# A change to a kernel

A Trainium2 kernel in raw Bass. Each change is traced through the code before it is run; then its result is given, and at the end why.

## The inputs

From the reference program:

~~~python
kernel_name = 'mk_prb_d2_jaxref_r4_91a37f'
~~~

The reference program's inputs, by name, type and shape:

~~~text
L0_attn_x: float32 [1, 4096, 256]
L0_attn_Wq: float32 [1024, 256]
L0_attn_Wk: float32 [1024, 256]
L0_attn_Wv: float32 [1024, 256]
L0_attn_Wo: float32 [256, 1024]
L0_attn_Wg: float32 [16, 256]
L0_attn_Wb: float32 [16, 256]
L0_attn_cq_w: float32 [1024, 1, 4]
L0_attn_cq_b: float32 [1024]
L0_attn_ck_w: float32 [1024, 1, 4]
L0_attn_ck_b: float32 [1024]
L0_attn_cv_w: float32 [1024, 1, 4]
L0_attn_cv_b: float32 [1024]
L0_ffn_router_w: float32 [16, 256]
L0_ffn_router_bias: float32 [16]
L0_ffn_up_proj: float32 [16, 256, 128]
L0_ffn_gate_proj: float32 [16, 256, 128]
L0_ffn_down_proj: float32 [16, 128, 256]
L0_ffn_sh_gate: float32 [256, 256]
L0_ffn_sh_up: float32 [256, 256]
L0_ffn_sh_down: float32 [256, 256]
L1_attn_Wq: float32 [256, 256]
L1_attn_bq: float32 [256]
L1_attn_Wk: float32 [256, 256]
L1_attn_bk: float32 [256]
L1_attn_Wv: float32 [256, 256]
L1_attn_bv: float32 [256]
L1_attn_Wo: float32 [256, 256]
L1_attn_bo: float32 [256]
L1_ffn_router_prob: float32 [4, 512, 4]
L1_ffn_norm_w: float32 [256]
L1_ffn_norm_b: float32 [256]
L1_ffn_q_w: float32 [256, 256]
L1_ffn_q_b: float32 [256]
L1_ffn_k_w: float32 [256, 256]
L1_ffn_k_b: float32 [256]
L1_ffn_v_w: float32 [256, 256]
L1_ffn_v_b: float32 [256]
L1_ffn_o_w: float32 [256, 256]
L1_ffn_o_b: float32 [256]
~~~

## The kernel

This version passes the check below. Parts that the changes do not touch are left out, as marked.

~~~python
from contextlib import ExitStack
import numpy as np
import concourse.bass as bass
from concourse import mybir
F32 = mybir.dt.float32
F16 = mybir.dt.float16
U32 = mybir.dt.uint32
ALU = mybir.AluOpType
ACT = mybir.ActivationFunctionType
AX = mybir.AxisListType
P = 128
T = 4096
D = 256
KC = D // P
NT = T // P
BLK = 512
NB = T // BLK
H0, KD = 16, 64
NPAIR = H0 * KD // P
C = 64
NCH = T // C
CPB = BLK // C
# ... lines 23 to 28 left out
HF = 8
DF = D // HF
# ... lines 31 to 35 left out
def shape_constants():
# ... lines 37 to 61 left out
    at = 0
    for name, a in parts.items():
        CONST_COLS[name] = (at, at + a.shape[1])
        at += a.shape[1]
    return np.ascontiguousarray(np.concatenate(list(parts.values()), 1).astype(np.float32))
# ... lines 67 to 71 left out
def wait_apart(eng, g, *waits):
    values = [eng.to_reg(value) for _, value in waits]
    eng.wait_ge(g.const_in, 16)
    for (sem, _), value in zip(waits, values):
        eng.wait_ge(sem, value)
def phase_norm_router(nc, g, ctx):
    def sb(name, shape, dt=F32):
        return ctx.enter_context(nc.sbuf_tensor(name, shape, dt))
    def ps(name, shape):
        return ctx.enter_context(nc.psum_tensor(name, shape, F32))
    sems = []
    def sem(name):
        sems.append(ctx.enter_context(nc.semaphore(name)))
        return sems[-1]
    G = BLK // P
# ... lines 87 to 131 left out
    def _(sp):
# ... lines 133 to 142 left out
        sp.wait_ge(cts_d, NB)
# ... lines 144 to 152 left out
    def _(dve):
# ... lines 154 to 163 left out
        def normalise(i):
            dve.wait_ge(rstd_d, i + 1)
            dve.wait_ge(xt_d, i * G)
            for r in range(G):
                v.tensor_scalar(xn[:, r, :], x_all[:, bass.ds(i * G + r, 1), :].rearrange("p a d -> p (a d)"),
                                mean_var[:, r, 0:1], rstd[:, r:r + 1], ALU.subtract, ALU.mult).then_inc(xn_d, 1)
# ... lines 170 to 173 left out
        def route(i):
# ... lines 175 to 186 left out
            v.reciprocal(share[:], total[:]).then_inc(wt_d, 1)
            dve.wait_ge(wt_d, i * 5 + 3)
            v.tensor_scalar(weight[:, :, 0], share[:], 0.5, None, ALU.mult).then_inc(wt_d, 1)
            dve.wait_ge(wt_d, i * 5 + 4)
            v.tensor_tensor(weight[:, :, 1], weight[:, :, 0], gap_e[:], ALU.mult).then_inc(wt_d, 1)
            dve.wait_ge(wt_d, i * 5 + 5)
            for r in range(G):
                v.tensor_scalar(first[:, r, :], g.c("iota"), top_f[:, r, 0:1], weight[:, r, 0:1],
                                ALU.is_equal, ALU.mult).then_inc(first_d, 1)
            dve.wait_ge(ct_d, i)
            for r in range(G):
                v.tensor_scalar(both[:, r, :], g.c("iota"), top_f[:, r, 1:2], weight[:, r, 1:2],
                                ALU.is_equal, ALU.mult).then_inc(first_d, 1)
# ... lines 200 to 203 left out
        with dve.Fori(0, NB - 1) as i:
# ... lines 205 to 208 left out
        add_bias(NB - 1)
        route(NB - 1)
        zg, zb = z_gates[:, :, 0:NPAIR], z_gates[:, :, NPAIR:]
        dve.wait_ge(z_d, NB)
        v.scalar_tensor_tensor(z_abs[:], zg, -1.0, zg, ALU.mult, ALU.max).then_inc(tail_v, 1)
# ... lines 214 to 218 left out
        v.reciprocal(g.beta[:], b_exp[:]).then_inc(tail_v, 1)
# ... lines 220 to 224 left out
    def _(pool):
        po = nc.gpsimd
        po.memset(g.minus_half[:], -0.5).then_inc(eps_d, 1)
        with pool.Fori(0, NB) as i:
# ... lines 229 to 233 left out
            po.tensor_copy(g.xn_t[:, :, bass.ds(i * BLK, BLK)].rearrange("p c (r t) -> p c r t", r=G),
                           xn_t[:].rearrange("p r c t -> p c r t")).then_inc(kept_d, 1)
    @block.scalar
    def _(act):
        a = nc.scalar
        def stage(i):
            act.wait_ge(lin_d, i)
            act.wait_ge(kept_d, i)
            for r in range(G):
                act.wait_ge(xt_d, i * G + (r + 1))
                a.activation(xn_t[:, r], p_xt[r][:, 0:D].rearrange("p (c t) -> p c t", c=KC), ACT.Copy).then_inc(stage_d, 1)
            act.wait_ge(lin_d, i + 1)
            a.activation(z_gates[:, bass.ds(i * CPB, CPB), :], p_gates[:, 0:CPB * 2 * NPAIR].rearrange("p (c n) -> p c n", c=CPB),
                         ACT.Copy).then_inc(z_d, 1)
# ... lines 248 to 250 left out
        def combine(i):
            act.wait_ge(ct_d, i + 1)
            a.activation(combine_t[:, bass.ds(i * BLK, BLK)], p_combine[0:NE, :], ACT.Copy).then_inc(cts_d, 1)
        stage(0)
        with act.Fori(0, NB - 1) as i:
# ... lines 256 to 258 left out
        exponential(NB - 1)
        combine(NB - 1)
# ... lines 261 to 266 left out
    def _(pe):
# ... lines 268 to 270 left out
        def products(i):
# ... lines 272 to 279 left out
            for r in range(G):
# ... lines 281 to 283 left out
                for q in range(P // C):
                    at = (r * (P // C) + q) * 2 * NPAIR
                    for h in range(2):
                        for c in range(KC):
                            last = te.matmul(p_gates[h * C:(h + 1) * C, at:at + 2 * NPAIR], xn_t[:, r, c, q * C:(q + 1) * C],
# ... lines 289 to 297 left out
        with pe.Fori(0, NB - 1) as i:
            products(i + 1)
            combine(i)
        combine(NB - 1)
# ... lines 302 to 307 left out
def phase_projections(nc, g, ctx):
    def sb(name, shape, dt=F32):
        return ctx.enter_context(nc.sbuf_tensor(name, shape, dt))
    def ps(name):
        return ctx.enter_context(nc.psum_tensor(name, [P, 512], F32))
    sems = []
    def sem(name):
        sems.append(ctx.enter_context(nc.semaphore(name)))
        return sems[-1]
# ... lines 317 to 322 left out
    raw = sb("raw", [P, RING, HALO + BLK])
    tails = sb("tails", [P, PROJ, HALO])
    conv = sb("conv", [P, RING, BLK])
# ... lines 326 to 328 left out
    square = sb("square", [P, 2, BLK])
    norm = sb("norm", [P, NPAIR, BLK])
# ... lines 331 to 341 left out
    def done(b, j):
        return b * PROJ + (j + 1)
    def blocks(engine, one):
        one(0)
        with engine.Fori(0, NB - 1) as i:
            one(i + 1)
    @block.sync
    def _(sp):
        sp.dma_start(conv_w[:], g.given["conv_w"][:, :, :, :]).then_inc(conv_in, 16)
        sp.dma_start(conv_b[:], g.given["conv_b"][:, :, :]).then_inc(conv_in, 16)
        def one(b):
            for n, name in enumerate("kqv"):
                if n == KEYS:
                    sp.wait_ge(key_d, b * NPAIR + NPAIR)
                else:
                    sp.wait_ge(done_d, done(b, (n + 1) * NPAIR - 1))
# ... lines 358 to 360 left out
        for n in range(3):
            sp.wait_ge(stored[n], 16 * NB)
    @block.tensor
    def _(pe):
        te = nc.tensor
        pe.wait_ge(g.proj_in, 16 * 3)
        def one(b):
            for j in range(PROJ):
                n, p = divmod(j, NPAIR)
                pe.wait_ge(raw_d, reused(b, j))
                for c in range(KC):
                    last = te.matmul(p_proj[j % RING][:], g.proj_w_sb[:, n, c, p * P:(p + 1) * P], g.xn_t[:, c, bass.ds(b * BLK, BLK)],
# ... lines 373 to 381 left out
    def _(act):
        a = nc.scalar
        act.wait_ge(scaled, 2)
        def one(b):
            for j in range(PROJ):
                n, p = divmod(j, NPAIR)
# ... lines 388 to 391 left out
                a.activation(raw[:, j % RING, HALO:], p_proj[j % RING][:], ACT.Copy).then_inc(raw_d, 1)
                if SQUARE_AT <= j < NPAIR + SQUARE_AT:
                    k = j - SQUARE_AT
                    act.wait_ge(norm_d, b * NPAIR + (k - 1) if k >= 2 else b * NPAIR)
                    act.wait_ge(done_d, done(b, k))
# ... lines 397 to 404 left out
    def _(dve):
        v = nc.vector
        dve.wait_ge(conv_in, 32)
        v.tensor_scalar(conv_w[:, QUERIES], conv_w[:, QUERIES], KD ** -0.5, None, ALU.mult).then_inc(scaled, 1)
        v.tensor_scalar(conv_b[:, QUERIES], conv_b[:, QUERIES], KD ** -0.5, None, ALU.mult).then_inc(scaled, 1)
        dve.wait_ge(scaled, 2)
        def one(b):
            for j in range(PROJ):
                n, p = divmod(j, NPAIR)
# ... lines 414 to 416 left out
                dve.wait_ge(raw_d, done(b, j))
                for tap in range(HALO):
                    if tap:
                        dve.wait_ge(conv_d, (b * PROJ + j) * (HALO - 1) + tap)
                    rows, cols = conv[:, j % RING, :], raw[:, j % RING, tap:tap + BLK]
                    w = conv_w[:, n, p, tap:tap + 1]
                    if tap < HALO - 1:
                        v.scalar_tensor_tensor(rows, cols, w, rows, ALU.mult, ALU.add).then_inc(conv_d, 1)
                    else:
                        chunks = "p (c t) -> p c t"
                        v.scalar_tensor_tensor(qkv[:, n, :, p, :], cols.rearrange(chunks, t=C), w, rows.rearrange(chunks, t=C),
                                               ALU.mult, ALU.add).then_inc(done_d, 1)
# ... lines 429 to 435 left out
    def _(pool):
        po = nc.gpsimd
        po.memset(tails[:], 0.0).then_inc(cleared, 1)
        pool.wait_ge(cleared, 1)
        def one(b):
            for j in range(PROJ):
                wait_apart(pool, g, (tail_d, b * PROJ + j), (done_d, reused(b, j)))
                po.tensor_copy(raw[:, j % RING, 0:HALO], tails[:, j, :]).then_inc(halo_d, 1)
                wait_apart(pool, g, (raw_d, done(b, j)), (halo_d, b * PROJ + (j + 1)))
                po.tensor_copy(tails[:, j, :], raw[:, j % RING, BLK:]).then_inc(tail_d, 1)
                for k in range(2 * (j - INVERT_AT), min(2 * (j - INVERT_AT) + 2, NPAIR)) if j >= INVERT_AT else ():
                    pool.wait_ge(rec_d, b + 1)
                    po.tensor_tensor(qkv[:, KEYS, :, k, :], qkv[:, KEYS, :, k, :], norm[:, k, :].rearrange("p (c t) -> p c t", t=C),
                                     ALU.mult).then_inc(key_d, 1)
        blocks(pool, one)
def phase_delta_experts(nc, g, ctx):
    def sb(name, shape, dt=F32):
        return ctx.enter_context(nc.sbuf_tensor(name, shape, dt))
    def ps(name, shape=None):
        return ctx.enter_context(nc.psum_tensor(name, shape or [P, NPAIR, C], F32))
    sems = []
    def sem(name):
        sems.append(ctx.enter_context(nc.semaphore("d_" + name)))
        return sems[-1]
    W = [P, NPAIR, C]
# ... lines 461 to 474 left out
    inv = sb("inv", W)
# ... lines 476 to 500 left out
    res_d, ress_d, w_d, u_d, udec_d, o_d, ocp_d = (sem(s) for s in ("res", "ress", "w", "u", "udec", "o", "ocp"))
# ... lines 502 to 506 left out
    def heads():
        for p in range(NPAIR):
            for h in range(2):
                yield p, slice(h * C, (h + 1) * C)
# ... lines 511 to 514 left out
    class Counts:
        def __init__(self, eng, m, loads, group, q):
# ... lines 517 to 519 left out
            self.older = None if q is None else keep(m - 1)
            self.level = [keep(m * NL + n) for n in range(NL + 1)]
            self.loads = keep(loads * (16 * LOADS))
            self.pairs = None if q is None else keep(group * (STEPS // 2) + q // 2)
            self.paired = None if q is None else keep(group * (STEPS // 2) + q // 2 + 1)
# ... lines 525 to 533 left out
    def work_at(at):
        at, c = divmod(at, KC)
        if at < 2:
            return at, 0, c
        if at == 3 * UNITS - 1:
            return 2, UNITS - 1, c
        u, part = divmod(at + 1, 3)
        return part, u - (part == 2), c
    def unit_at(at, after):
        at -= after * KC
        part, u, c = work_at(at) if at >= 0 else (None, None, None)
# ... lines 545 to 552 left out
    def _(sp):
# ... lines 554 to 568 left out
        def group(i, last):
            each_step = NE // SHARES // STEPS
            for q in range(STEPS):
# ... lines 572 to 576 left out
                sp.wait_ge(o_d, i * STEPS + (q + 1))
# ... lines 578 to 582 left out
    def _(pe):
# ... lines 584 to 591 left out
        def of(buffer, r=None):
            if r is None:
                return lambda p, hs: buffer[hs, p, :]
            return lambda p, hs: buffer[hs, r, p, :]
        def experts(i, at):
            part, u, c = work_at(at)
# ... lines 598 to 614 left out
        def one(n, r, prepare, through):
# ... lines 616 to 624 left out
            def level_b(k):
                if prepare:
                    wait_apart(pe, g, (rows_d, n.now), (inv1_d, n.now), (up_d, n.level[k - 1]), (step_d, n.level[k]))
                    if k < NL:
                        for p, hs in heads():
                            last = te.matmul(p_low[hs, p, :], inv[hs, p, :], step[hs, p, :], start=False, stop=k == NL - 1, skip_group_check=True)
# ... lines 631 to 633 left out
                if prepare:
                    each(p_up, of(step), of(inv)).then_inc(upmm_d, 1)
# ... lines 636 to 657 left out
            if through:
# ... lines 659 to 662 left out
                last.then_inc(o_d, 1)
# ... lines 664 to 668 left out
            if prepare:
                wait_apart(pe, g, (att_d, n.now), (inv1_d, n.now))
                for p, hs in heads():
                    last = te.matmul(p_low[hs, p, :], inv[hs, p, :], g.c("eye_c")[hs, :], start=p == 0, stop=False, skip_group_check=True)
# ... lines 673 to 689 left out
    def _(act):
        a = nc.scalar
        act.wait_ge(cleared, 3)
        def one(n, r, prepare, through):
# ... lines 694 to 698 left out
            def after(at):
                u = unit_at(at, 0)
                if u is not None:
# ... lines 702 to 704 left out
            def copy_low(k):
                if prepare:
                    act.wait_ge(lowmm_d, n.level[k + 1])
                    a.activation(inv_low[:], p_low[:], ACT.Copy).then_inc(lowc_d, 1)
# ... lines 709 to 722 left out
            if through:
                act.wait_ge(res_d, n.last)
                a.activation(resid[:], p_a[:], ACT.Copy).then_inc(ress_d, 1)
# ... lines 726 to 728 left out
            if prepare:
# ... lines 730 to 732 left out
                a.activation(k_row[:, r], p_up[:], ACT.Copy).then_inc(rows_d, 1)
            fill(1)
            if through:
                act.wait_ge(proj_d, n.pairs)
                act.wait_ge(o_d, n.last)
                a.activation(o_t[:, s], p_a[:], ACT.Copy).then_inc(ocp_d, 1)
# ... lines 739 to 748 left out
            if through and s == 1:
                act.wait_ge(proj_d, n.paired)
                a.activation(g.attn_tok[:, bass.ds(n.group * (STEPS // 2) + n.q // 2, 1), :].rearrange("p a d -> p (a d)"),
                             p_b[:].rearrange("p n t -> p (n t)")[:, 0:D], ACT.Copy).then_inc(tok_d, 1)
            fill(1)
            if n.q == STEPS - 1:
                act.wait_ge(down_d, n.group * UNITS + UNITS)
                a.activation(g.xn_t[:, :, bass.ds(n.group * SUB, SUB)], p_out[:], ACT.Copy).then_inc(acc_d, 1)
        chunks(act, one)
    @block.vector
    def _(dve):
# ... lines 760 to 762 left out
        def one(n, r, prepare, through):
# ... lines 764 to 768 left out
            def after(at):
                u = unit_at(at, 1)
                if u is not None:
                    h = act_h[:, u % 2, :]
                    dve.wait_ge(tanh_d, n.group * UNITS + (u + 1))
                    v.scalar_tensor_tensor(h, h, 1.0, p_gu[u % 2][:, 0, :], ALU.add, ALU.mult).then_inc(silu_d, 1)
                    dve.wait_ge(silu_d, n.group * UNITS + (u + 1))
                    v.tensor_tensor(h, h, p_gu[u % 2][:, 1, :], ALU.mult).then_inc(glu_d, 1)
            if prepare:
# ... lines 778 to 785 left out
                v.scalar_tensor_tensor(k_g[:, r], k_t[:, r], -1.0, grow[:, r, :, 0:C], ALU.mult, ALU.mult).then_inc(kg_d, 1)
            fill(1)
            if prepare:
                dve.wait_ge(kk_d, n.now)
                dve.wait_ge(relb_d, n.now)
                v.tensor_tensor(upper[:], p_half[:], upper[:], ALU.mult).then_inc(upper_d, 1)
            fill(2)
            if prepare:
                if through:
                    dve.wait_ge(o_d, n.older)
                dve.wait_ge(rel_d, n.now)
                dve.wait_ge(qk_d, n.now)
                v.tensor_tensor(qk[:, r], p_low[:], rel[:, r, :, 1:], ALU.mult).then_inc(att_d, 1)
            fill(1)
            if through:
                dve.wait_ge(udec_d, n.older)
                dve.wait_ge(w_d, n.last)
                v.tensor_tensor(u[:], p_b[:], per_pair(g.beta, n.m - 1), ALU.mult).then_inc(u_d, 1)
# ... lines 804 to 812 left out
            for k in range(1, NL + 1):
                if prepare:
                    dve.wait_ge(half_d, n.level[k])
                    v.tensor_tensor(step[:], p_half[:], over_pairs(masks[:, k - 1, :]), ALU.mult).then_inc(step_d, 1)
                fill(2)
                if prepare:
# ... lines 819 to 825 left out
                    v.tensor_tensor(inv[:] if k < NL else inv_fin[:, r], inv[:], p_up[:], ALU.add).then_inc(up_d, 1)
# ... lines 827 to 830 left out
    def _(pool):
        po = nc.gpsimd
# ... lines 833 to 836 left out
        def one(n, r, prepare, through):
# ... lines 838 to 842 left out
            def after(at):
                i = n.group
                u = unit_at(at, 1)
                if u is not None:
# ... lines 847 to 851 left out
                    po.tensor_tensor(hidden[:, u % 2, :], act_h[:, u % 2, :], share[:, u // SHARES % 2, u % SHARES, :] if u < NE else half[:],
                                     ALU.mult).then_inc(hid_d, 1)
            if through:
                pool.wait_ge(state_d, n.last)
                po.tensor_tensor(state_dec[:], state[:], spread(grow[:, s, :, C:C + 1], W), ALU.mult).then_inc(sdec_d, 1)
            if prepare:
                pool.wait_ge(half_d, n.level[0])
                pool.wait_ge(rel_d, n.now)
                po.tensor_tensor(upper[:], rel[:, r, :, 0:C], per_pair(g.beta, n.m), ALU.mult).then_inc(relb_d, 1)
            fill(1)
            if prepare:
                pool.wait_ge(up_d, n.level[0])
                pool.wait_ge(upper_d, n.now)
                po.tensor_tensor(inv[:], upper[:], over_pairs(g.c("couples")), ALU.mult).then_inc(off_d, 1)
                pool.wait_ge(off_d, n.now)
                po.tensor_tensor(inv[:], over_pairs(g.c("eye_c")), inv[:], ALU.subtract).then_inc(inv1_d, 1)
            fill(2)
            fill(2)
            if through:
                pool.wait_ge(u_d, n.last)
                po.tensor_tensor(u_dec[:], u[:], spread(rel[:, s, :, C:C + 1], W), ALU.mult).then_inc(udec_d, 1)
            fill(1)
            if prepare:
                pool.wait_ge(grow_d, n.now)
                pool.wait_ge(qk_d, n.now)
                po.tensor_tensor(q_t[:, r], q_t[:, r], grow[:, r, :, 1:], ALU.mult).then_inc(qg_d, 1)
            fill(PLACES - 6)
        chunks(pool, one)
def phase_second_norm(nc, g, ctx):
    def sb(name, shape, dt=F32):
        return ctx.enter_context(nc.sbuf_tensor(name, shape, dt))
    def ps(name):
        return ctx.enter_context(nc.psum_tensor(name, [P, 512], F32))
    sems = []
    def sem(name):
        sems.append(ctx.enter_context(nc.semaphore("s_" + name)))
        return sems[-1]
# ... lines 889 to 921 left out
    zeros = sb("zeros", [P, BLK], F16)
# ... lines 923 to 928 left out
        sem(n) for n in ("moe", "tok", "half", "x1", "st1", "mv1", "ve1", "rs1", "xn1", "st2", "mv2", "ve2", "rs2", "z"))
    xnt_d, xns_d, zt_d, zs_d, kv_d, q_d, qk_d, v_d = (sem(n) for n in ("xnt", "xns", "zt", "zs", "kv", "q", "qk", "v"))
    kpre_d, vone_d, kmin_d, kexp_d, kf_d, sum_d, acc_d, qmin_d, qmax_d, qexp_d, qf_d = (
        sem(n) for n in ("kpre", "vone", "kmin", "kexp", "kf", "sum", "acc", "qmin", "qmax", "qexp", "qf"))
# ... lines 933 to 954 left out
    def _(sp):
# ... lines 956 to 964 left out
        def one(a, b):
            if a is not None:
                sp.wait_ge(half_d, a.free)
                sp.dma_start(x_in[:, a.r, :], g.given["x"][bass.ds(a.t * P, P), :]).then_inc(x_d[a.r], 16)
            if b is not None:
# ... lines 970 to 983 left out
    def _(pool):
        po = nc.gpsimd
# ... lines 986 to 988 left out
        def one(a, b):
# ... lines 990 to 995 left out
            if a is not None:
# ... lines 997 to 1003 left out
            if b is not None:
# ... lines 1005 to 1013 left out
    def _(pe):
        te = nc.tensor
        pe.wait_ge(w_in, 16 * LOADS)
        def one(a, b):
            if a is not None:
# ... lines 1019 to 1023 left out
            if b is None:
# ... lines 1025 to 1064 left out
    def _(act):
        a_ = nc.scalar
        act.wait_ge(ready, READY)
        def one(a, b):
            if b is None:
# ... lines 1070 to 1073 left out
            a_.activation(xn1_t[:, r], p_xn[:, 0:D].rearrange("p (c t) -> p c t", c=KC), ACT.Copy).then_inc(xns_d, 1)
# ... lines 1075 to 1090 left out
            a_.activation(qk_parts[:, r, 0], qk_f[:, r], ACT.Copy).then_inc(hi_d, 1)
            act.wait_ge(rest_d, t + 1)
            a_.activation(qk_parts[:, r, 1], qk_rest[:, r], ACT.Copy).then_inc(lo_d, 1)
        steps(act, one)
    @block.vector
    def _(dve):
# ... lines 1097 to 1100 left out
        for n in range(2):
            for c in range(KC):
                for e in range(EX):
                    v.tensor_scalar(norm_t[:, n, c, e * TILES:(e + 1) * TILES], spread(keep[:, c, e:e + 1], [P, TILES]),
                                    norm_wb[:, c, n:n + 1], None, ALU.mult).then_inc(ready, 1)
        v.tensor_scalar(qk_b[:], qk_b[:], QK_SCALE, None, ALU.mult).then_inc(ready, 1)
        v.memset(g.kv_sum[:], 0.0).then_inc(acc_d, 1)
        def one(a, b):
# ... lines 1109 to 1115 left out
                v.tensor_tensor(x1[:, r, :], x1[:, r, :], g.attn_tok[:, bass.ds(t, 1), :].rearrange("p a d -> p (a d)"), ALU.add).then_inc(x1_d, 1)
                wait_apart(dve, g, (x1_d, t + 1))
                v.bn_stats(stats[:, r, 0, :], x1[:, r, :]).then_inc(st1_d, 1)
                wait_apart(dve, g, (st1_d, t + 1))
                v.bn_aggr(mean_var[:, r, 0, :], stats[:, r, 0, :]).then_inc(mv1_d, 1)
            def normed():
                t, r = a.t, a.r
                dve.wait_ge(xnt_d, a.free)
                dve.wait_ge(rs1_d, t + 1)
                v.tensor_scalar(xn1[:, r, :], x1[:, r, :], mean_var[:, r, 0, 0:1], rstd[:, r, 0:1], ALU.subtract, ALU.mult).then_inc(xn1_d, 1)
                wait_apart(dve, g, (xn1_d, t + 1))
                v.bn_stats(stats[:, r, 1, :], xn1[:, r, :]).then_inc(st2_d, 1)
                wait_apart(dve, g, (st2_d, t + 1))
                v.bn_aggr(mean_var[:, r, 1, :], stats[:, r, 1, :]).then_inc(mv2_d, 1)
            def nested():
                t, r = a.t, a.r
                dve.wait_ge(zt_d, a.free)
                dve.wait_ge(rs2_d, t + 1)
                v.tensor_scalar(z[:, r, :], xn1[:, r, :], mean_var[:, r, 1, 0:1], rstd[:, r, 1:2], ALU.subtract, ALU.mult).then_inc(z_d, 1)
            def keys_values():
                t, r = b.t, b.r
                dve.wait_ge(sum_d, b.free)
                dve.wait_ge(kf_d, b.free)
                dve.wait_ge(kv_d, t + 1)
                v.tensor_tensor(k_pre[:, r, :], p_kv[:, 0:D], kv_b[:, 0:D], ALU.add).then_inc(kpre_d, 1)
                v.tensor_tensor(v_ones[:, r, :, 0:P], p_kv[:, D:].rearrange("p (c t) -> p c t", c=KC),
                                kv_b[:, D:].rearrange("p (c t) -> p c t", c=KC), ALU.add).then_inc(vone_d, 1)
                dve.wait_ge(kpre_d, t + 1)
                v.tensor_scalar(k_min[:, r, :], k_pre[:, r, :], 0.0, None, ALU.min).then_inc(kmin_d, 1)
            def queries():
                t, r = b.t, b.r
                dve.wait_ge(qf_d, b.free)
                dve.wait_ge(q_d, t + 1)
                for c in range(KC):
                    v.tensor_scalar(q_min[:, r, c, :], p_q[:, c * P:(c + 1) * P], q_b[:, c:c + 1], 0.0, ALU.add, ALU.min).then_inc(qmin_d, 1)
                    v.tensor_scalar(q_max[:, r, c, :], p_q[:, c * P:(c + 1) * P], q_b[:, c:c + 1], 0.0, ALU.add, ALU.max).then_inc(qmax_d, 1)
                dve.wait_ge(kexp_d, t + 1)
                v.scalar_tensor_tensor(k_feat[:, r, :], k_pre[:, r, :], 0.0, k_min[:, r, :], ALU.max, ALU.add).then_inc(kf_d, 1)
            def sums():
                t = b.t
                dve.wait_ge(v_d, t + 1)
                v.tensor_tensor(g.v_one[:, bass.ds(t, 1), :, 0:3:2, :].rearrange("p a n h d -> p (a n) h d"),
                                p_v[:, 0:D].rearrange("p (n h d) -> p n h d", h=2, d=DF), v_b[:].rearrange("p (n h d) -> p n h d", h=2, d=DF),
                                ALU.add).then_inc(vout_d, 1)
                dve.wait_ge(acc_d, t + 1)
                dve.wait_ge(sum_d, t + 1)
                v.tensor_tensor(g.kv_sum[:].rearrange("p c n -> p (c n)"), g.kv_sum[:].rearrange("p c n -> p (c n)"),
                                p_sum[:, 0:KC * (P + 1)], ALU.add).then_inc(acc_d, 1)
            if a is not None:
                residual()
            if b is not None:
                keys_values()
            if a is not None:
                normed()
            if b is not None:
                queries()
            if a is not None:
                nested()
            if b is not None:
                sums()
        steps(dve, one)
def phase_attention(nc, g, ctx):
    def sb(name, shape, dt=F32):
        return ctx.enter_context(nc.sbuf_tensor(name, shape, dt))
    sems = []
    def sem(name):
        sems.append(ctx.enter_context(nc.semaphore("a_" + name)))
        return sems[-1]
    HP = HF // 2
    NKT = T // P
    KB = T // BLK
    SUB = BLK // P
# ... lines 1188 to 1197 stand in the diff
    FINAL_AT = (20, 22, 24, 26)
    DENS_AT, DENR_AT = (1, 4), 17
    NUMS_AT = (3, 7)
    keys = sb("keys", [P, HF, T], F16)
    queries = sb("queries", [P, HP, 2, BLK], F16)
    eye_h = sb("eye_h", [P, P], F16)
    prob = sb("prob", [P, 2, 2, BLK])
    part_max = sb("part_max", [P, 2 * SUB, KB])
    row_max = sb("row_max", [P, 2 * SUB])
# ... lines 1207 to 1212 stand in the diff
    ks_block = sb("ks_block", [P, KC, P])
    den = sb("den", [P, KC, BLK])
    lin = sb("lin", [P, KC, BLK])
    lin_o = sb("lin_o", [P, KC, D])
    nest_o = sb("nest_o", [P, KC, D])
    nest_ob = sb("nest_ob", [P, KC, NB, D])
    bias = sb("bias", [P, D])
    nest_b = sb("nest_b", [P, D])
    bias_b = sb("bias_b", [P, NB, D])
    base = sb("base_block", [P, SUB, D])
    out = sb("out_tile", [P, SUB, D])
    p_s = [ctx.enter_context(nc.psum_tensor(f"p_s{n}", [P, 2, BLK], F32)) for n in range(2)]
    p_m = [ctx.enter_context(nc.psum_tensor(f"p_m{n}", [P, BLK], F32)) for n in range(2)]
    p_o = ctx.enter_context(nc.psum_tensor("p_o", [P, BLK], F32))
    p_f = ctx.enter_context(nc.psum_tensor("p_f", [P, BLK], F32))
    w_in, cleared, ready = sem("w_in"), sem("cleared"), sem("ready")
    keys_in = [sem(f"keys_in{n}") for n in range(HP)]
# ... lines 1230 to 1236 stand in the diff
    READY = 3 * NB + sum(D >> (b * EX // NB) < D for b in range(NB)) + 2 * KC
    g.used_sems = sems
    def place(h):
        return h // (HF // KC), (h % (HF // KC)) * DF
    def blocks(engine, one):
        one(0, None)
# ... lines 1243 to 1249 stand in the diff
    block = ctx.enter_context(nc.Block())
    @block.sync
    def _(sp):
        def load_queries(b, p):
            for hh in range(2):
                c, at = place(2 * p + hh)
                for n, part in enumerate((0, 0, 1)):
                    sp.dma_start(queries[n * DF:(n + 1) * DF, p, hh, :],
                                 g.parts_d[part * 2 * KC + c, at:at + DF, bass.ds(b * BLK, BLK)]).then_inc(q_in[p], 16)
        for p in range(HP):
            load_queries(0, p)
            for h in (2 * p, 2 * p + 1):
                c, at = place(h)
                for n, part in enumerate((0, 1, 0)):
                    sp.dma_start(keys[n * DF:(n + 1) * DF, h, :], g.parts_d[part * 2 * KC + KC + c, at:at + DF, 0:T]).then_inc(keys_in[p], 16)
            if p == 0:
                for dst, src in ((lin_o[:], g.given["lin_o_t"].rearrange("(c p) n -> p c n", p=P)),
                                 (nest_o[:], g.given["nest_o_t"].rearrange("(c p) n -> p c n", p=P)),
                                 (bias[:], g.given["lin_o_b"].partition_broadcast(P)), (nest_b[:], g.given["nest_o_b"].partition_broadcast(P))):
                    sp.dma_start(dst, src).then_inc(w_in, 16)
        def store(b):
            sp.wait_ge(out_d, b * SUB + SUB)
            sp.dma_start(g.out[bass.ds(b * BLK, BLK), :].rearrange("(s p) d -> p s d", p=P), out[:]).then_inc(out_out, 16)
        def one(b, before):
            sp.wait_ge(nums_d, b * KC)
            sp.dma_start(lin_q[:], g.lin_q_d[:, :, bass.ds(b * BLK, BLK)].rearrange("c p t -> p c t")).then_inc(lq_in, 16)
            for p in range(HP):
                sp.wait_ge(s_d, (b * HP + p + 1) * NKT)
                load_queries(b + 1, p)
                if p == 0:
                    if before is not None:
                        store(before)
                    sp.wait_ge(out_d, b * SUB)
                    sp.dma_start(base[:], g.base_d[bass.ds(b * BLK, BLK), :].rearrange("(s p) d -> p s d", p=P)).then_inc(base_in, 16)
        blocks(sp, one)
        store(NB - 1)
        sp.wait_ge(out_out, 16 * NB)
    @block.gpsimd
    def _(pool):
        po = nc.gpsimd
        po.tensor_copy(eye_h[:], g.c("eye")).then_inc(cleared, 1)
        po.memset(nest_ob[:], 0.0).then_inc(cleared, 1)
        pool.wait_ge(cleared, 2)
        po.memset(keys[ROW:KR, :, :], MAX_ROW).then_inc(cleared, 1)
        pool.wait_ge(w_in, 64)
        pool.wait_ge(cleared, 3)
        keep = g.c("keep").rearrange("p (c e) -> p c e", c=KC)
        for b in range(NB):
            e = b * EX // NB
            m = D >> e
            for c in range(KC):
                po.tensor_scalar(nest_ob[:, c, b, 0:m], nest_o[:, c, 0:m], keep[:, c, e:e + 1], None, ALU.mult).then_inc(ready, 1)
            po.tensor_tensor(bias_b[:, b, 0:m], bias[:, 0:m], nest_b[:, 0:m], ALU.add).then_inc(ready, 1)
            if m < D:
                po.tensor_copy(bias_b[:, b, m:], bias[:, m:]).then_inc(ready, 1)
        for c in range(KC):
            po.tensor_tensor(kv_block[:, c, :], g.kv_sum[:, c, 0:P], g.c("head_block"), ALU.mult).then_inc(ready, 1)
            po.tensor_scalar(ks_block[:, c, :], g.c("head_block"), g.kv_sum[:, c, P:], None, ALU.mult).then_inc(ready, 1)
        pool.wait_ge(ready, READY)
        def normalise(n, p):
# ... lines 1310 to 1317 stand in the diff
                    if before is not None:
                        normalise(before * HP + (HP - 1), HP - 1)
                    pool.wait_ge(attn_d, b * HF)
                    pool.wait_ge(base_in, b * 16 + 16)
                    po.tensor_tensor(base[:], base[:], spread(bias_b[:, bass.ds(b, 1), :], [P, SUB, D]), ALU.add).then_inc(bb_d, 1)
                    pool.wait_ge(bb_d, b + 1)
                    pool.wait_ge(fin_d, b * SUB)
                else:
                    normalise(b * HP + (p - 1), p - 1)
        blocks(pool, one)
        normalise(NB * HP - 1, HP - 1)
    @block.tensor
    def _(pe):
        te = nc.tensor
        def max_product(n, p, k):
            hh, sub, kb = max_step(k)
            pe.wait_ge(red_d, n * NMAX + (k - 1) if k >= 2 else n * NMAX)
            te.matmul(p_m[k % 2][:], queries[0:ROW, p, hh, sub * P:(sub + 1) * P], keys[0:ROW, 2 * p + hh, kb * BLK:(kb + 1) * BLK],
                      start=True, stop=True).then_inc(mm_d, 1)
        def max_rows(n):
            wait_apart(pe, g, (neg_d, n + 1))
            for hh in range(2):
                for sub in range(SUB):
                    last = te.matmul(p_m[hh][ROW:KR, sub * P:(sub + 1) * P], neg_max[:, hh * SUB + sub:hh * SUB + sub + 1], eye_h[:],
                                     start=True, stop=True)
            last.then_inc(row_d, 1)
        def values(n, p, j, hh):
# ... lines 1345 to 1350 stand in the diff
            if hh == 1:
                product.then_inc(pv_d, 1)
        def final(b, s):
            if s == 0:
                pe.wait_ge(lin_d, b * KC + KC)
                pe.wait_ge(attn_d, b * HF + HF)
            pe.wait_ge(out_d, b * SUB + s)
            for c in range(KC):
                te.matmul(p_f[:, 0:D], lin[:, c, s * P:(s + 1) * P], lin_o[:, c, :], start=c == 0, stop=False)
            for c in range(KC):
                last = te.matmul(p_f[:, 0:D], attn[:, c, s * P:(s + 1) * P], nest_ob[:, c, bass.ds(b, 1), :].rearrange("p a d -> p (a d)"),
                                 start=False, stop=c == KC - 1)
            last.then_inc(fin_d, 1)
        pe.wait_ge(q_in[0], 16 * LOADS)
        pe.wait_ge(keys_in[0], 16 * LOADS)
        for k in range(NMAX):
            max_product(0, 0, k)
        pe.wait_ge(cleared, 3)
        max_rows(0)
        def one(b, before):
            for p in range(HP):
                n = b * HP + p
# ... lines 1373 to 1379 stand in the diff
                    last.then_inc(s_d, 1)
                    if j == 0:
                        pe.wait_ge(keys_in[nxt], 16 * LOADS)
# ... lines 1383 to 1391 stand in the diff
                        final(before, FINAL_AT.index(j))
                    if p == 1 and j in DENS_AT:
                        c = DENS_AT.index(j)
                        if c == 0:
                            pe.wait_ge(ready, READY)
                            pe.wait_ge(lq_in, b * 16 + 16)
                            pe.wait_ge(out_d, b * SUB)
                        else:
                            pe.wait_ge(dene_d, b * KC + c)
                        te.matmul(p_f[:], ks_block[:, c, :], lin_q[:, c, :], start=True, stop=True).then_inc(dens_d, 1)
                    if p == 3 and j in NUMS_AT:
                        c = NUMS_AT.index(j)
                        pe.wait_ge(dene_d, b * KC + KC)
                        pe.wait_ge(lin_d, b * KC + c)
# ... lines 1406 to 1414 stand in the diff
    def _(act):
        a = nc.scalar
        def copy_rows(n, p):
            act.wait_ge(row_d, n + 1)
# ... lines 1419 to 1434 stand in the diff
        def max_reduce(n, k):
            hh, sub, kb = max_step(k)
            dve.wait_ge(mm_d, n * NMAX + (k + 1))
            v.tensor_reduce(part_max[:, hh * SUB + sub, kb:kb + 1], p_m[k % 2][:], AX.X, ALU.max).then_inc(red_d, 1)
        def max_end(n):
            dve.wait_ge(row_d, n)
            dve.wait_ge(red_d, n * NMAX + NMAX)
            v.tensor_reduce(row_max[:], part_max[:], AX.X, ALU.max).then_inc(max_d, 1)
            dve.wait_ge(max_d, n + 1)
            v.tensor_scalar(neg_max[:], row_max[:], -1.0 / MAX_ROW, None, ALU.mult).then_inc(neg_d, 1)
# ... lines 1445 to 1455 stand in the diff
                dve.wait_ge(out_out, b * 16)
            dve.wait_ge(fin_d, b * SUB + (s + 1))
            v.tensor_tensor(out[:, s, :], p_f[:, 0:D], base[:, s, :], ALU.add).then_inc(out_d, 1)
        for k in range(NMAX):
            max_reduce(0, k)
        max_end(0)
        def one(b, before):
            for p in range(HP):
                n = b * HP + p
                if p > 0:
                    done = b * HP + (p - 1)
                elif before is not None:
# ... lines 1468 to 1479 stand in the diff
                    if p == 0 and before is not None and j - 1 in FINAL_AT:
                        add_base(before, FINAL_AT.index(j - 1))
                    if p == 1 and j - 1 in DENS_AT:
                        c = DENS_AT.index(j - 1)
                        if c == 0:
                            dve.wait_ge(lin_d, b * KC)
                        dve.wait_ge(dens_d, b * KC + (c + 1))
                        v.tensor_scalar(den[:, c, :], p_f[:], 1e-6, None, ALU.add).then_inc(dene_d, 1)
                    if p in (1, 2) and DENR_AT <= j < DENR_AT + PIECES:
                        c, i = p - 1, j - DENR_AT
                        dve.wait_ge(dene_d, b * KC + (c + 1))
                        piece = den[:, c, i * PW:(i + 1) * PW]
                        v.reciprocal(piece, piece).then_inc(denr_d, 1)
                    if p == 3 and j - 1 in NUMS_AT:
                        c = NUMS_AT.index(j - 1)
                        if c == 0:
                            dve.wait_ge(fin_d, b * SUB)
                            dve.wait_ge(denr_d, (b + 1) * (KC * PIECES))
                        dve.wait_ge(nums_d, b * KC + (c + 1))
                        v.tensor_tensor(lin[:, c, :], p_f[:], den[:, c, :], ALU.mult).then_inc(lin_d, 1)
# ... lines 1500 to 1506 stand in the diff
def clear_semaphores(nc, g):
    runs = []
    for num in sorted(sem.num for sem in g.used_sems):
        if runs and num == runs[-1][1]:
            runs[-1][1] = num + 1
        else:
            runs.append([num, num + 1])
    for start, end in runs:
        nc.gpsimd.sem_clear(range(start, end))
def build(nc, shapes):
    g = Shared()
    g.given = {name: nc.dram_tensor(name, shape, F32, kind="ExternalInput").ap() for name, shape in shapes.items()}
    g.const_d = g.given["constants"]
    g.out = nc.dram_tensor("out", (T, D), F32, kind="ExternalOutput").ap()
    g.chunks_d = {n: nc.dram_tensor(f"{n}_d", (NCH, P, NPAIR * C), F32, kind="Internal").ap() for n in "kqv"}
    g.sums_d = nc.dram_tensor("sums_d", (NCH, 2, NPAIR * C), F32, kind="Internal").ap()
    g.combine_d = nc.dram_tensor("combine_d", (NE, T), F32, kind="Internal").ap()
    g.parts_d = nc.dram_tensor("parts_d", (2 * 2 * KC, P, T + BLK), F16, kind="Internal").ap()
    g.lin_q_d = nc.dram_tensor("lin_q_d", (KC, P, T), F32, kind="Internal").ap()
    g.base_d = nc.dram_tensor("base_d", (T, D), F32, kind="Internal").ap()
    with ExitStack() as whole:
        def sb(name, shape, dt=F32):
            return whole.enter_context(nc.sbuf_tensor(name, shape, dt))
        until_norm = whole.enter_context(ExitStack())
        g.xn_t = until_norm.enter_context(nc.sbuf_tensor("xn_t_all", [P, KC, T], F32, side="right"))
        g.const = sb("const", list(CONSTANTS.shape))
        g.c = lambda name: g.const[:, CONST_COLS[name][0]:CONST_COLS[name][1]]
        g.minus_half = sb("minus_half", [P, 1])
        g.beta = sb("beta", [P, NCH, NPAIR])
        g.cum = sb("cum", [P, NCH, NPAIR])
        g.proj_in = whole.enter_context(nc.semaphore("proj_in"))
        g.experts_in = whole.enter_context(nc.semaphore("experts_in"))
        g.const_in = whole.enter_context(nc.semaphore("const_in"))
        rows = "(c p) n -> p c n"
        with ExitStack() as until_sum:
            def sb3(name, shape):
                return until_sum.enter_context(nc.sbuf_tensor(name, shape, F32))
            g.gate_w_sb = sb3("gate_w_sb", [P, KC, NE, HID])
            g.up_w_sb = sb3("up_w_sb", [P, KC, NE, HID])
            g.down_w_sb = sb3("down_w_sb", [HID, NE, D])
            g.sh_gate_sb = sb3("sh_gate_sb", [P, KC, 2 * HID])
            g.sh_up_sb = sb3("sh_up_sb", [P, KC, 2 * HID])
            g.sh_down_sb = sb3("sh_down_sb", [P, 2, D])
            g.expert_loads = [(g.down_w_sb[:], g.given["down_w"].rearrange("e p d -> p e d")),
                              (g.sh_gate_sb[:], g.given["sh_gate_t"].rearrange(rows, p=P)), (g.sh_up_sb[:], g.given["sh_up_t"].rearrange(rows, p=P)),
                              (g.sh_down_sb[:], g.given["sh_down_t"].rearrange(rows, p=P))]
            for c in range(KC):
                g.expert_loads += [(g.gate_w_sb[:, c], g.given["gate_p"][:, c * P:(c + 1) * P, :].rearrange("e p h -> p e h")),
                                   (g.up_w_sb[:, c], g.given["up_w"][:, c * P:(c + 1) * P, :].rearrange("e p h -> p e h"))]
            with nc.sbuf_tensor("proj_w_sb", [P, 3, KC, H0 * KD], F32) as g.proj_w_sb:
                g.proj_loads = [(g.proj_w_sb[:, n], g.given[w].rearrange(rows, p=P)) for n, w in enumerate(("wk_t", "wq_t", "wv_t"))]
                with ExitStack() as ctx:
                    phase_norm_router(nc, g, ctx)
                clear_semaphores(nc, g)
                with ExitStack() as ctx:
                    phase_projections(nc, g, ctx)
                clear_semaphores(nc, g)
            g.attn_tok = until_norm.enter_context(nc.sbuf_tensor("attn_tok", [P, NT, D], F32, side="right"))
            with ExitStack() as ctx:
                phase_delta_experts(nc, g, ctx)
            clear_semaphores(nc, g)
        g.v_one = sb("v_one", [P, NT, HF // 2, 3, DF])
        g.kv_sum = sb("kv_sum", [P, KC, P + 1])
        with ExitStack() as ctx:
            phase_second_norm(nc, g, ctx)
        until_norm.close()
        with ExitStack() as ctx:
            phase_attention(nc, g, ctx)
INPUTS = {}
def lay_out(inputs):
    a = {k: np.asarray(v) for k, v in inputs.items()}
# ... lines 1578 to 1612 left out
~~~

## The check

Each version is built for the chip and then run in the instruction-level simulator with its race detector on. The run must end, and the outputs must be finite and agree with the reference within bounds. A version can fail by a data race, a semaphore race, a deadlock, NaN or inf, wrong values, a read of memory that it has not written, or a refusal by the build. The simulator fills memory that was never written with NaN and refuses most reads of bytes that still belong to an earlier tile.

## Change 1, to the kernel above

~~~diff
--- before.py
+++ after.py
@@ -1188,10 +1188,12 @@
     ROW = 3 * DF
     KR = ROW + 1
     VW = 2 * DF
-    NUM = (slice(0, DF), slice(3 * DF, P))
-    DEN = (slice(DF, 2 * DF), slice(2 * DF, 3 * DF))
+    HEAD = (slice(0, DF), slice(DF, 2 * DF))
+    LAST_NUM = slice(3 * DF, P)
+    DENS = slice(DF, 3 * DF)
     NMAX = 2 * SUB * KB
     MAX_END = NKT - 3
+    THIRD_AT = (10, 12, 14, 26, 27, 28)
     PIECES = 8
     PW = BLK // PIECES
     MAX_ROW = 2.0 ** 15
@@ -1207,6 +1209,7 @@
     neg_max = sb("neg_max", [P, 2 * SUB], F16)
     o_raw = sb("o_raw", [P, BLK])
     o_inv = sb("o_inv", [P, BLK])
+    o_odd = sb("o_odd", [P, BLK])
     attn = sb("attn", [P, KC, BLK])
     lin_q = sb("lin_q", [P, KC, BLK])
     kv_block = sb("kv_block", [P, KC, P])
@@ -1230,7 +1233,7 @@
     q_in = [sem(f"q_in{n}") for n in range(HP)]
     s_d, exp_d, pv_d, mm_d, red_d, max_d, neg_d, row_d, rowc_d = (
         sem(n) for n in ("s", "exp", "pv", "mm", "red", "max", "neg", "row", "rowc"))
-    o_d, inv_d, attn_d = sem("o"), sem("inv"), sem("attn")
+    o_d, odd_d, inv_d, attn_d = sem("o"), sem("odd"), sem("inv"), sem("attn")
     lq_in, base_in, dens_d, dene_d, denr_d, nums_d, lin_d, fin_d, bb_d, out_d, out_out = (
         sem(n) for n in ("lq_in", "base_in", "dens", "dene", "denr", "nums", "lin", "fin", "bb", "out", "out_out"))
     LOADS = 6
@@ -1243,7 +1246,8 @@
         with engine.Fori(0, NB - 1) as i:
             one(i + 1, i)
     def max_steps(j):
-        return range(NMAX * j // MAX_END, NMAX * (j + 1) // MAX_END) if j < MAX_END else range(0)
+        start = 2 * j + sum(t < j for t in THIRD_AT)
+        return range(start, start + 2 + (j in THIRD_AT)) if j < MAX_END else range(0)
     def max_step(k):
         hh, rest = divmod(k, NMAX // 2)
         return (hh,) + divmod(rest, KB)
@@ -1310,8 +1314,12 @@
             for hh in range(2):
                 c, at = place(2 * p + hh)
                 pool.wait_ge(attn_d, n * 2 + hh)
-                pool.wait_ge(inv_d, (n * 2 + hh + 1) * PIECES)
-                po.tensor_tensor(attn[at:at + DF, c, :], o_raw[NUM[hh], :], o_inv[NUM[hh], :], ALU.mult).then_inc(attn_d, 1)
+                if hh == 0:
+                    pool.wait_ge(inv_d, (n + 1) * PIECES)
+                else:
+                    pool.wait_ge(odd_d, n + 1)
+                nums = (o_raw, o_odd)[hh]
+                po.tensor_tensor(attn[at:at + DF, c, :], nums[HEAD[hh], :], o_inv[HEAD[hh], :], ALU.mult).then_inc(attn_d, 1)
         def one(b, before):
             for p in range(HP):
                 if p == 0:
@@ -1345,6 +1353,7 @@
             if hh == 0:
                 if j == 0:
                     pe.wait_ge(o_d, n)
+                    pe.wait_ge(odd_d, n)
                 pe.wait_ge(exp_d, n * NKT + (j + 1))
             product = te.matmul(p_o[64 * hh:64 * hh + VW, :], g.v_one[:, j, p, hh:hh + 2, :].rearrange("p a d -> p (a d)"), prob[:, j % 2, hh, :],
                                 start=j == 0, stop=j == NKT - 1)
@@ -1373,7 +1382,7 @@
                 nxt = (p + 1) % HP
                 pe.wait_ge(rowc_d, n * 2 + 2)
                 for j in range(NKT):
-                    pe.wait_ge(exp_d, n * NKT + (j - 1) if j >= 2 else n * NKT)
+                    pe.wait_ge(exp_d, n * NKT + (j - 1) if before is not None or p > 0 or j > 0 else 0)
                     for hh in range(2):
                         last = te.matmul(p_s[j % 2][:, hh, :], keys[0:KR, 2 * p + hh, j * P:(j + 1) * P], queries[0:KR, p, hh, :],
                                          start=True, stop=True)
@@ -1383,9 +1392,13 @@
                         pe.wait_ge(q_in[nxt], (b + 1) * (16 * LOADS) if p < HP - 1 else (b + 2) * (16 * LOADS))
                     for k in max_steps(j)[:2]:
                         max_product(n + 1, nxt, k)
-                    if j >= 1:
-                        for hh in range(2):
+                    for hh in range(2):
+                        if j > 0:
                             values(n, p, j - 1, hh)
+                        elif p > 0:
+                            values(b * HP + (p - 1), p - 1, NKT - 1, hh)
+                        elif before is not None:
+                            values(before * HP + (HP - 1), HP - 1, NKT - 1, hh)
                     for k in max_steps(j)[2:]:
                         max_product(n + 1, nxt, k)
                     if p == 0 and before is not None and j in FINAL_AT:
@@ -1406,9 +1419,9 @@
                         te.matmul(p_f[:], kv_block[:, c, :], lin_q[:, c, :], start=True, stop=True).then_inc(nums_d, 1)
                     if j == NKT - 2:
                         max_rows(n + 1)
-                for hh in range(2):
-                    values(n, p, NKT - 1, hh)
         blocks(pe, one)
+        for hh in range(2):
+            values(NB * HP - 1, HP - 1, NKT - 1, hh)
         for s in range(SUB):
             final(NB - 1, s)
     @block.scalar
@@ -1419,16 +1432,25 @@
             for hh in range(2):
                 a.activation(queries[ROW:KR, p, hh, :], p_m[hh][ROW:KR, :], ACT.Copy).then_inc(rowc_d, 1)
         copy_rows(0, 0)
+        def take_odd(n):
+            act.wait_ge(attn_d, n * 2)
+            act.wait_ge(pv_d, n * NKT + NKT)
+            a.activation(o_odd[HEAD[1], :], p_o[LAST_NUM, :], ACT.Copy).then_inc(odd_d, 1)
         def one(b, before):
             for p in range(HP):
                 n = b * HP + p
                 for j in range(NKT):
-                    act.wait_ge(pv_d, n * NKT + (j - 1) if j >= 2 else n * NKT)
+                    act.wait_ge(pv_d, n * NKT + (j - 1) if before is not None or p > 0 or j > 0 else 0)
                     act.wait_ge(s_d, n * NKT + (j + 1))
                     a.activation(prob[:, j % 2], p_s[j % 2][:], ACT.Exp, scale=SCORE_SCALE).then_inc(exp_d, 1)
+                    if j == 0 and p > 0:
+                        take_odd(b * HP + (p - 1))
+                    elif j == 0 and before is not None:
+                        take_odd(before * HP + (HP - 1))
                     if j == NKT - 2:
                         copy_rows(n + 1, (p + 1) % HP)
         blocks(act, one)
+        take_odd(NB * HP - 1)
     @block.vector
     def _(dve):
         v = nc.vector
@@ -1445,11 +1467,10 @@
         def take(n):
             dve.wait_ge(attn_d, n * 2)
             dve.wait_ge(pv_d, n * NKT + NKT)
-            v.tensor_copy(o_raw[:], p_o[:]).then_inc(o_d, 1)
+            v.tensor_copy(o_raw[0:3 * DF, :], p_o[0:3 * DF, :]).then_inc(o_d, 1)
         def invert(n, i):
-            hh, i = divmod(i, PIECES)
             dve.wait_ge(o_d, n + 1)
-            v.reciprocal(o_inv[NUM[hh], i * PW:(i + 1) * PW], o_raw[DEN[hh], i * PW:(i + 1) * PW]).then_inc(inv_d, 1)
+            v.reciprocal(o_inv[0:2 * DF, i * PW:(i + 1) * PW], o_raw[DENS, i * PW:(i + 1) * PW]).then_inc(inv_d, 1)
         def add_base(b, s):
             if s == 0:
                 dve.wait_ge(bb_d, b + 1)
@@ -1468,12 +1489,12 @@
                     done = before * HP + (HP - 1)
                 else:
                     done = None
-                if done is not None:
-                    take(done)
                 for j in range(NKT):
                     for k in max_steps(j):
                         max_reduce(n + 1, k)
-                    if done is not None and 1 <= j <= 2 * PIECES:
+                    if done is not None and j == 0:
+                        take(done)
+                    if done is not None and 1 <= j <= PIECES:
                         invert(done, j - 1)
                     if j == MAX_END:
                         max_end(n + 1)
@@ -1500,7 +1521,7 @@
         blocks(dve, one)
         last = NB * HP - 1
         take(last)
-        for i in range(2 * PIECES):
+        for i in range(PIECES):
             invert(last, i)
         for s in range(SUB):
             add_base(NB - 1, s)
~~~

### Trace

1. Hunks in order.
 - Constants: `NUM`/`DEN` become `HEAD`, `LAST_NUM`, `DENS`; `THIRD_AT` is new.
 - New SBUF buffer `o_odd` [128, 512] F32 and new semaphore `odd_d`.
 - `max_steps` is recomputed from `THIRD_AT`.
 - Pool `normalise`: new waits and operands.
 - PE `values`: one more wait, `odd_d`. The score wait on `exp_d` is loosened at j = 0 and 1. The last `values` of a pair moves into the next pair's j = 0.
 - ACT: new `take_odd`, and the `pv_d` wait is loosened.
 - DVE: `take` covers 96 rows, `invert` covers 64 rows in 8 pieces, and `take` moves after the first reductions.

2. `max_steps`: NMAX = 2·4·8 = 64 and MAX_END = 29. j = 0 gives 0,1. j = 10 gives 20..22 and j = 11 starts at 23. j = 26 starts at 52+3 = 55 and takes 3, j = 27 starts at 58, and j = 28 covers 61..63. Every k from 0 to 63 appears once in order, and PE and DVE share the function. The range at j = 29 is empty, so `max_end` there finds red_d = (n+2)·64 reachable.

3. Layout of `p_o`. `v_one[:, j, p, hh:hh+2, :]` has slots values, ones, values, with values added to slots `0:3:2`. hh = 0 fills rows 0:32 numerator and 32:64 denominator. hh = 1 fills rows 64:96 denominator and 96:128 numerator. `DENS` = 32:96 therefore holds both denominators, and `o_inv[0:64]` gets head 0 in rows 0:32 and head 1 in rows 32:64. `HEAD[1]` = 32:64 matches `o_odd[HEAD[1], :]`, copied from `p_o[LAST_NUM, :]` (96:128). Values come out right.

4. Unwritten rows: `o_raw` rows 96:128, `o_inv` rows 64:128 and `o_odd` outside 32:64 are never written now. Their reads are `o_raw[HEAD[0]]`, `o_raw[DENS]`, `o_inv` 0:64 and `o_odd` 32:64. None touches an unwritten row.

5. Score buffers. `p_s[j % 2]` for (n, j) was last read by global exp step 32n+j−2, so exp_d ≥ 32n+j−1 is needed. For n = 5, j = 0 the wait is 159, meaning step 158 (j = 30) has finished; the buffer read by step 159 is the other one. j = 1 waits for 160. For n = 0, j = 0 the wait is 0 and j = 1 gives 0. Exact.

6. `prob[:, j % 2]`: ACT waits pv_d ≥ 32n+j−1. At n = 5, j = 0 that is 159, so product j = 30 of pair 4 has finished reading slot 0. Product 31 still reads slot 1. At j = 1 the wait is 160. No overwrite is early.

7. Does each product run exactly once? Pair n runs j−1 for j = 1..31 (products 0..30), and product 31 comes at the next pair's j = 0. With p > 0 it is `b * HP + (p - 1)`. With p = 0 in the loop it is `before * HP + 3`, pair index 3. b = 0, p = 0 issues none. After `blocks`, `values(NB * HP - 1, HP - 1, NKT - 1, hh)` closes pair 31. pv_d still totals 32 per pair, and the accumulation flags keep start at 0 and stop at 31.

8. `p_o` reuse: `values(n, p, 0, 0)` waits `o_d` ≥ n and `odd_d` ≥ n, so both copies of pair n−1 are complete. Both copies wait pv_d ≥ 32n, attached to the second head's matmul; the Trainium skill's TensorE page says matmuls complete in program order, so the first head's is finished too.

9. `take` on DVE and `take_odd` on ACT may read one bank together. Is that a bank conflict? DVE reads rows 0:96, quadrants 0 to 2; ACT reads 96:128, quadrant 3. The Trainium skill's PSUM page says different quadrants of one bank may be accessed together, and its runs were clean. No collision by that rule.

10. SBUF reuse: `take`(n) waits attn_d ≥ 2n, after both multiplies of n−1, covering `o_raw`; `invert` follows it through o_d, covering `o_inv`. `take_odd`(n) waits the same value, covering `o_odd`. Pool hh = 0 waits inv_d ≥ 8(n+1), implying `take`. Hh = 1 runs on the same queue after that wait and adds odd_d ≥ n+1. The dropped second `inv_d` wait is subsumed because one instruction now inverts both heads.

11. Deadlock at j = 0. PE issues scores (n,0), waits keys and queries, issues two max products needing red_d ≥ 64(n+1), then product 31 of n−1. ACT runs exp (n,0), then `take_odd` waits pv_d = 32n. DVE reduces the two products first, then `take`. PE's product needs exp_d = 32n, reached by ACT before it enters pair n. red_d = 64(n+1) came from the preceding pair's reductions, so nothing waits backwards. With `take` before the reductions PE would still progress; no cycle exists there.

12. Block boundary: Pool normalises pair 4b−1 before waiting `fin_d`; PE `final` at j = 20..26 needs attn_d = 8b. DVE inverts at j = 1..8, ahead of that. `take_odd`(4b) needs attn_d = 8b, given by that same normalise. Tail: `take`(31), `take_odd`(31) and `normalise(NB * HP - 1, ...)` all have product 31 issued before the tail `final`. It drains.

13. Space: `o_odd` adds 2048 bytes. The attention phase's buffers plus `v_one`, `kv_sum`, `beta` and `cum` sum to about 200,250 of about 212,800 bytes, leaving about 12.5 KB for `const`, whose width is left out. The added semaphore's number depends on unseen allocation. Both stay open but look small.

14. Operand legality: the Pool multiply's inputs both start at 0 or both at 32. The ACT copy moves quadrant 3 to quadrant 1, with 32 rows and F32. `v.reciprocal(o_inv[0:2 * DF, ...], o_raw[DENS, ...])` reads 64 partitions from partition 32. Is a 64-row span allowed from partition 32? Former operands there spanned 32 rows. The Trainium skill does not say that a span is limited by its start; it requires dim 0 to step one row, which holds. No printed line decides this, so it remains the chief exposure to a build refusal.

15. Weighing: ordering, counts and layout hold at the first, middle and last trips. The riskiest new access by timing is ACT's read of `p_o[LAST_NUM, :]`, closed by `pe.wait_ge(odd_d, n)` and by the separate quadrants. The remaining doubt is the 32:96 operand, a refusal if any. The forecast is that the version should pass, with modest confidence.

Verdict before the run: it passes the check (chance of passing: 56 in 100).

### Result

The version was refused by the build.

~~~text
AssertionError: Reciprocal input 0 (o_raw) accesses 64 partitions starting at partition 32; an SBUF/PSUM operand of a non-DMA instruction must start at partition 0 (up to 128 partitions), 64 (up to 64) or 32 or 96 (up to 32)
  line 1521, in _: blocks(dve, one)
  line 1245, in blocks: one(0, None)
  line 1498, in one: invert(done, j - 1)
  line 1473, in invert: v.reciprocal(o_inv[0:2 * DF, i * PW:(i + 1) * PW], o_raw[DENS, i * PW:(i + 1) * PW]).then_inc(inv_d, 1)
~~~

## Trying a fix

Step 14 isolated this operand. The message's "64 partitions starting at partition 32" is `o_raw[DENS, ...]`, with `DENS = slice(DF, 3 * DF)`, and a start at 32 permits at most 32. The repair must gather both denominators at rows 0:64 of `o_raw`, keeping one reciprocal per piece and moving head 0's numerator elsewhere.

~~~diff
--- before.py
+++ after.py
@@ -1190,6 +1190,6 @@
     VW = 2 * DF
     HEAD = (slice(0, DF), slice(DF, 2 * DF))
-    LAST_NUM = slice(3 * DF, P)
-    DENS = slice(DF, 3 * DF)
+    NUM = (slice(0, DF), slice(3 * DF, P))
+    DEN = (slice(DF, 2 * DF), slice(2 * DF, 3 * DF))
     NMAX = 2 * SUB * KB
     MAX_END = NKT - 3
@@ -1317,8 +1317,6 @@
                 if hh == 0:
                     pool.wait_ge(inv_d, (n + 1) * PIECES)
-                else:
-                    pool.wait_ge(odd_d, n + 1)
-                nums = (o_raw, o_odd)[hh]
-                po.tensor_tensor(attn[at:at + DF, c, :], nums[HEAD[hh], :], o_inv[HEAD[hh], :], ALU.mult).then_inc(attn_d, 1)
+                pool.wait_ge(odd_d, n * 2 + (hh + 1))
+                po.tensor_tensor(attn[at:at + DF, c, :], o_odd[HEAD[hh], :], o_inv[HEAD[hh], :], ALU.mult).then_inc(attn_d, 1)
         def one(b, before):
             for p in range(HP):
@@ -1353,6 +1351,6 @@
             if hh == 0:
                 if j == 0:
-                    pe.wait_ge(o_d, n)
-                    pe.wait_ge(odd_d, n)
+                    pe.wait_ge(o_d, n * 2)
+                    pe.wait_ge(odd_d, n * 2)
                 pe.wait_ge(exp_d, n * NKT + (j + 1))
             product = te.matmul(p_o[64 * hh:64 * hh + VW, :], g.v_one[:, j, p, hh:hh + 2, :].rearrange("p a d -> p (a d)"), prob[:, j % 2, hh, :],
@@ -1436,5 +1434,6 @@
             act.wait_ge(attn_d, n * 2)
             act.wait_ge(pv_d, n * NKT + NKT)
-            a.activation(o_odd[HEAD[1], :], p_o[LAST_NUM, :], ACT.Copy).then_inc(odd_d, 1)
+            for hh in range(2):
+                a.activation(o_odd[HEAD[hh], :], p_o[NUM[hh], :], ACT.Copy).then_inc(odd_d, 1)
         def one(b, before):
             for p in range(HP):
@@ -1468,8 +1467,9 @@
             dve.wait_ge(attn_d, n * 2)
             dve.wait_ge(pv_d, n * NKT + NKT)
-            v.tensor_copy(o_raw[0:3 * DF, :], p_o[0:3 * DF, :]).then_inc(o_d, 1)
+            for hh in range(2):
+                v.tensor_copy(o_raw[HEAD[hh], :], p_o[DEN[hh], :]).then_inc(o_d, 1)
         def invert(n, i):
-            dve.wait_ge(o_d, n + 1)
-            v.reciprocal(o_inv[0:2 * DF, i * PW:(i + 1) * PW], o_raw[DENS, i * PW:(i + 1) * PW]).then_inc(inv_d, 1)
+            dve.wait_ge(o_d, n * 2 + 2)
+            v.reciprocal(o_inv[0:2 * DF, i * PW:(i + 1) * PW], o_raw[0:2 * DF, i * PW:(i + 1) * PW]).then_inc(inv_d, 1)
         def add_base(b, s):
             if s == 0:
~~~

The reciprocal now reads and writes 64 rows from partition 0, and every copy spans one quadrant at a legal start. `o_d` and `odd_d` rise by two per pair, and all their waits are rescaled. DVE reads quadrants 1 and 2 of `p_o` while ACT reads 0 and 3. No buffer or semaphore is added. The remaining risk is whatever the refusal hid, such as the moved product at a pair's boundary. Chance of passing: 80 in 100.

The patched version passed the check.

The run confirms that reading `o_raw[0:2 * DF, ...]` from partition 0 ends the refusal, and that no second fault shows in the check; the patched version was not run on a chip. The patch cures the fault and keeps eight reciprocals per pair. It gives up the single `take` copy and the use of head 0's numerator from `o_raw`: ACT now copies both numerators, and Pool's head 0 multiply waits on `odd_d` too. The "must" before the patch is too strong: by the message, a 64-row operand may also start at partition 64, so rows 64:128 of `o_raw` were another legal place, and one reciprocal per head would also have ended the refusal, with twice as many reciprocals.

## Why change 1 failed

The deciding rule comes from the build's message: the start partition of a non-DMA operand limits its span. The first kernel kept within it because it inverted each head alone, in `o_raw[DEN[hh], ...]`: 32 rows from 32, then 32 rows from 64. The output `o_inv[0:2 * DF, ...]` was legal already; only the merged input broke the rule.

On a chip. The build refuses this version, so no program exists and nothing reaches a chip.

The trace in hindsight. Step 14 found the fault but did not settle it. It asked the exact question, "Is a 64-row span allowed from partition 32?", and noted that the former operands spanned 32 rows. The dim 0 step rule that it set beside the question concerns a different restriction. Step 15 went wrong: it named the 32:96 operand as the remaining doubt yet forecast a pass. Step 1 also has a small slip: the score wait on `exp_d` is loosened only at j = 0, since at j = 1 the new `n * NKT + (j - 1)` equals the old `n * NKT`.

The printed code gave a warning. The operands around these buffers that start at 32 or 96 span at most 32 rows: `DEN[0]`, `NUM[1]`, `ROW:KR`. The 64-row outputs `p_o[64 * hh:64 * hh + VW, :]` start at 0 or 64. The merged `DENS` broke that pattern. That is a hint, not proof of the rule.

The recounts of 64 max products in step 2 and of a wait of 159 at n = 5 in steps 5 and 6 hold. The refused version never ran, so the ordering arguments of steps 8 to 12 were not tested on it. The patched version keeps the moved product and the moved `take`, and it passed, but its copies and its counts on `o_d` and `odd_d` differ.

To carry over. When two partition slices are merged into one compute operand, check start and span together for every input and output: from 0 up to 128 partitions, from 64 up to 64, from 32 or 96 up to 32.
